# A change to a kernel

A Trainium2 kernel in raw Bass. Each change is traced through the code before it is run; then its result is given, and at the end why.

## The kernel

This version passes the check below. Parts that the changes do not touch are left out, as marked.

~~~python
from contextlib import ExitStack
import numpy as np
import concourse.bass as bass
from concourse import mybir
P = 128
NB = 32
NS = 8
NTOK = NB * P
SCALE = float(1.0 / np.sqrt(8.0))
MDIV = 16.0
# ... lines 11 to 20 stand in the diff
        self.h = handle
        self.n = 0
class Queue:
# ... lines 24 to 26 left out
    def wait(self, toks):
        for t in toks:
            if t is None:
                continue
            s, v = t
            if self.reached.get(id(s), 0) < v:
                self.reached[id(s)] = v
                self._w(s.h, v)
    def _w(self, h, v):
        self.q.append(lambda e: e.wait_ge(h, v))
    def put(self, fn, after=(), sig=None, by=1):
        self.wait(after)
# ... lines 39 to 43 left out
        self.q.append(lambda e: fn(e).then_inc(h, by))
# ... lines 45 to 48 left out
class Ops:
    def __init__(self):
        self.pe, self.act, self.dve, self.pool, self.sp = Queue(), Queue(), Queue(), Queue(), Queue()
    def mm(self, out, lhsT, rhs, start=True, stop=True, after=(), sig=None):
        return self.pe.put(lambda e: e.matmul(out, lhsT, rhs, start=start, stop=stop), after, sig)
    def tr(self, out, in_, ident, after=(), sig=None):
        return self.pe.put(lambda e: e.transpose(out, in_, ident), after, sig)
    def actf(self, out, in_, func, bias=0.0, scale=1.0, after=(), sig=None):
        return self.act.put(lambda e: e.activation(out, in_, func, bias=bias, scale=scale), after, sig)
    def acopy(self, out, in_, after=(), sig=None):
        return self.act.put(lambda e: e.copy(out, in_), after, sig)
    def copy(self, q, out, in_, after=(), sig=None):
        return q.put(lambda e: e.tensor_copy(out, in_), after, sig)
    def tt(self, q, out, a, b, op, after=(), sig=None):
        return q.put(lambda e: e.tensor_tensor(out, a, b, op), after, sig)
    def ts(self, q, out, a, s1, s2, op0, op1, after=(), sig=None):
        if s2 is None:
            return q.put(lambda e: e.tensor_scalar(out, a, s1, None, op0), after, sig)
        return q.put(lambda e: e.tensor_scalar(out, a, s1, s2, op0, op1), after, sig)
    def stt(self, out, a, s, b, op0, op1, after=(), sig=None):
        return self.dve.put(lambda e: e.scalar_tensor_tensor(out, a, s, b, op0, op1), after, sig)
    def red(self, out, in_, op, after=(), sig=None):
        return self.dve.put(lambda e: e.tensor_reduce(out, in_, AX_X, op), after, sig)
    def recip(self, out, in_, after=(), sig=None):
        return self.dve.put(lambda e: e.reciprocal(out, in_), after, sig)
    def memset(self, q, out, v, after=(), sig=None):
# ... lines 75 to 83 stand in the diff
        def sb(name, shape, dt=F32):
            return st.enter_context(nc.sbuf_tensor(name, shape, dt))
        def sem(name):
            return Sem(st.enter_context(nc.semaphore(name)))
        pe_w = sem("pe_w")
        pe_s = sem("pe_s")
        pe_st = sem("pe_st")
        pe_pv = sem("pe_pv")
        ac_w = sem("ac_w")
        ac_e = sem("ac_e")
        dv_w = sem("dv_w")
        dv_m = sem("dv_m")
        pl_w = sem("pl_w")
# ... lines 97 to 103 stand in the diff
        wOl = sb("wOl", [P, P], F16)
        wGh = sb("wGh", [P, 192], F16)
        wGl = sb("wGl", [P, 192], F16)
        wSh = sb("wSh", [64, P], F16)
        wSl = sb("wSl", [64, P], F16)
# ... lines 109 to 113 left out
        TBO = sb("TBO", [P, P])
        TT = sb("TT", [P, 2])
        G2 = sb("G2", [P, 16, 2])
        ones = sb("ones", [1, P])
        small = sb("small", [P, 32])
        ident = cst[:, 0:P]
        XS = [sb(f"XS{i}", [P, 4, P]) for i in range(4)]
        CX = [sb(f"CX{i}", [P, 512]) for i in range(2)]
        CT = [sb(f"CT{i}", [P, 2, 512], F16) for i in range(3)]
        XN = sb("XN", [P, 4, P])
        XT = [sb(f"XT{i}", [P, 2, 512], F16) for i in range(3)]
        F = [sb(f"F{i}", [P, 512]) for i in range(2)]
# ... lines 126 to 132 stand in the diff
        E = [sb(f"E{i}", [P, 512]) for i in range(5)]
        OP = [sb(f"OP{i}", [P, 512]) for i in range(2)]
        R = [sb(f"R{i}", [P, 16, 2]) for i in range(2)]
        RG = [sb(f"RG{i}", [P, 16, 2]) for i in range(2)]
        NR = [sb(f"NR{i}", [P, 16, 2, 8]) for i in range(2)]
# ... lines 138 to 143 stand in the diff
        mv1 = sb("mv1", [P, 4, 2])
        rs1 = sb("rs1", [P, 4])
        st2 = sb("st2", [P, 4, 6])
# ... lines 147 to 153 stand in the diff
        EX1 = sb("EX1", [P, 4, 64])
        SG = sb("SG", [P, 4, 64])
        SC = sb("SC", [P, 4, 64])
# ... lines 157 to 167 left out
        GR = sb("GR", [P, 4, 12])
        G8 = sb("G8", [P, 4, 8])
        PN = sb("PN", [P, 4, 8])
        MS = sb("MS", [P, 4, 64])
        M8 = sb("M8", [P, 4, 8])
        MR = sb("MR", [P, 4, 64])
# ... lines 174 to 180 stand in the diff
        s_w = sem("s_w")
        s_wst = [sem(f"s_wst{i}") for i in range(2)]
        o.dma(SP, wstage[:, 0:640], wA, sig=s_w)
# ... lines 184 to 189 stand in the diff
        s_x = [sem(f"s_x{i}") for i in range(4)]
        s_c = [sem(f"s_c{i}") for i in range(2)]
        x_in, c_in = {}, {}
        x_done, cx_done = {}, {}
        def load(s):
            x_in[s] = o.dma(SP, XS[s % 4][:, :, :], x[4 * s:4 * s + 4].rearrange("b t d -> t b d"),
                            after=[x_done.get(s - 4)], sig=s_x[s % 4])
            c_in[s] = o.dma(SP, CX[s % 2][:, :], ctxT[:, 512 * s:512 * s + 512],
                            after=[cx_done.get(s - 2)], sig=s_c[s % 2])
        load(0)
        load(1)
        wh = o.acopy(wAh[:, :], wstage[:, 0:640], after=[w_in], sig=ac_w)
        wl = o.tt(DV, wAl[:, :], wstage[:, 0:640], wAh[:, :], ALU.subtract, after=[w_in, wh], sig=dv_w)
        wA_ok = [wh, wl]
        woh = o.acopy(wOh[:, :], wstage[:, 640:768], sig=ac_w)
        wgh = o.acopy(wGh[:, :], wstage[:, 768:960], sig=ac_w)
        wol = o.tt(PL, wOl[:, :], wstage[:, 640:768], wOh[:, :], ALU.subtract, after=[w_in, woh], sig=pl_w)
        wgl = o.tt(PL, wGl[:, :], wstage[:, 768:960], wGh[:, :], ALU.subtract, after=[wgh], sig=pl_w)
        wO_ok, wG_ok = [woh, wol], [wgh, wgl]
        wsh = o.acopy(wSh[:, :], wstage[0:64, 960:1088], sig=ac_w)
        wsl = o.tt(PL, wSl[:, :], wstage[0:64, 960:1088], wSh[:, :], ALU.subtract, after=[wsh], sig=pl_w)
        wS_ok = [wsh, wsl]
        for i in range(2):
# ... lines 213 to 219 stand in the diff
            pad_z = o.memset(DV, QB[i][:, :, :, :], 0.0, sig=dv_w)
        on1 = o.memset(PL, ones[:, :], 1.0, sig=pl_w)
        gs_c = o.memset(PL, GS[:, :, 8:12], BIG, sig=pl_w)
        mh_c = o.memset(PL, mh[:, :], -0.5, sig=pl_w)
# ... lines 224 to 230 stand in the diff
        a1 = o.actf(TT[:, :], bcT[:, 208:210], ACT.Tanh, after=[bct], sig=ac_w)
        a2 = o.actf(small[:, 0:16], bcT[:, 192:208], ACT.Exp, scale=-1.0, after=[bct], sig=ac_w)
        a3 = o.actf(gcol[:, 0:1], colT[:, 5:6], ACT.Exp, scale=-1.0, after=[w_in], sig=ac_w)
        d = o.ts(DV, small[:, 0:16], small[:, 0:16], 1.0, None, ALU.add, None, after=[a2], sig=dv_w)
        d2 = o.ts(DV, gcol[:, 0:1], gcol[:, 0:1], 1.0, None, ALU.add, None, after=[a3], sig=dv_w)
        g1 = o.recip(G2[:, :, 1], small[:, 0:16], after=[d], sig=dv_w)
        d3 = o.recip(gcol[:, 1:2], gcol[:, 0:1], after=[d2], sig=dv_w)
        g_ok = o.ts(DV, G2[:, :, 0], G2[:, :, 1], -1.0, 1.0, ALU.mult, ALU.add, after=[g1], sig=dv_w)
        d4 = o.tt(DV, gcol[:, 2:3], colT[:, 4:5], colT[:, 3:4], ALU.subtract, after=[w_in], sig=dv_w)
# ... lines 240 to 244 left out
        tbo = o.ts(DV, TBO[:, :], psD[:, 0:P], TT[:, 0:1], None, ALU.mult, None, after=[t, a1], sig=dv_w)
        psD_free = [tbo]
        bias64 = bcT[:, 128:192]
        free = {"A": psD_free, "C": [], "V": []}
        pad_ok, xt_ok, ct_ok = {}, {}, {}
        s_pad = [sem(f"s_pad{i}") for i in range(2)]
        s_pada = [sem(f"s_pada{i}") for i in range(2)]
        last_st = {}
        last_s = {}
        last_v = {}
        hl_used = {}
# ... lines 256 to 265 left out
                def f():
                    st_["st", b] = o.dve.put(lambda e: e.bn_stats(st1[:, b, :], X[:, b, :]), [x_in[s], rs_done.get(s - 1)], dv_w)
                return f
            def aggr(b):
                def f():
                    st_["mv"] = o.dve.put(lambda e: e.bn_aggr(mv1[:, b, :], st1[:, b, :]), [st_["st", b]], dv_w)
# ... lines 272 to 276 left out
                def f():
                    t = o.ts(DV, XN[:, b, :], X[:, b, :], mv1[:, b, 0:1], rs1[:, b:b + 1], ALU.subtract, ALU.mult,
                             after=[st_["rs"], xtr_done.get(s - 1)], sig=dv_w)
                    st_["xn"] = xn_done[s] = rs_done[s] = t
# ... lines 281 to 287 left out
                def f():
                    for b in (2 * h, 2 * h + 1):
                        t = o.tr(psA[:, 128 * b:128 * b + 128], XN[:, b, :], ident,
                                 after=[st_["xn"], w_in] + free["A"], sig=pe_w)
                    st_["t"] = xtr_done[s] = t
# ... lines 293 to 301 left out
                def f():
                    w = wA_ok + (xt_ok[s] if k < 2 else ct_ok[s]) + free["A"]
                    o.mm(psA[:, :], wAh[:, c0:c0 + P], src[:, 0, :], stop=False, after=w)
                    o.mm(psA[:, :], wAh[:, c0:c0 + P], src[:, 1, :], start=False, stop=False)
# ... lines 306 to 339 left out
        rs_done, xn_done, xtr_done, f_free = {}, {}, {}, [None, None]
        smax = {}
        m_ok = {}
        nS = [0]
        s_m = [sem(f"s_m{i}") for i in range(2)]
# ... lines 345 to 404 left out
        e_free, op_free, op_ok, o_ok = {}, {}, {}, {}
# ... lines 406 to 420 left out
        def otail(b):
# ... lines 422 to 424 left out
                def f():
                    for i in (2 * k, 2 * k + 1):
                        t = o.tr(psC[:, 128 * i:128 * i + 128], OP[b % 2][:, 128 * i:128 * i + 128], ident,
                                 after=[op_ok[b]] + free["C"], sig=pe_w)
                    c["t"] = op_free[b] = t
# ... lines 430 to 443 left out
            def l():
                dst = O[s % 2][:, q, :].rearrange("p (h r) -> p h r", h=16)
                n4 = NR[b % 2]
                o_ok[b] = o.tt(DV, dst, n4[:, :, 0, :], n4[:, :, 1, :], ALU.add,
                               after=[c["n"], otr_done.get(s - 2)], sig=dv_w)
            return [(3, g(0)), (4, g(1)), (5, h), (6, k), (7, l)]
        c_rg, c_nr, otr_done = {}, {}, {}
        of_free, x2_done, xf_free, cw_ok, x1_ok, x2t_ok = [None], {}, [None], {}, {}, {}
        rt = {}
# ... lines 453 to 458 stand in the diff
            def otr(h):
                def f():
                    for b in (2 * h, 2 * h + 1):
                        t = o.tr(psD[:, 128 * b:128 * b + 128], O[s % 2][:, b, :], ident,
                                 after=[o_ok[4 * s + 3]] + free["A"], sig=pe_w)
                    c["t"] = otr_done[s] = t
                return f
            def ots():
                a, b, d = split(psD[:, :], OF[:, :], OT[:, 0, :], OT[:, 1, :], [c["t"], y_done.get(s - 1)], [of_free[0]])
# ... lines 468 to 486 left out
            def stats(b):
                def f():
                    c["st", b] = o.dve.put(lambda e: e.bn_stats(st2[:, b, :], X1[:, 4 * s + b, :]), [x1_ok[s]], dv_w)
                return f
            def aggr(b):
                def f():
                    c["mv"] = o.dve.put(lambda e: e.bn_aggr(mv2[:, b, :], st2[:, b, :]), [c["st", b]], dv_w)
                return f
            def rstd():
                t = o.ts(PL, rs2[:, :], mv2[:, :, 1], EPS, None, ALU.add, None, after=[c["mv"]], sig=pl_w)
# ... lines 497 to 509 stand in the diff
                a, b, d = split(psD[:, :], XF[:, :], X2T[:, s, 0, :], X2T[:, s, 1, :], [c["t"]], [xf_free[0]])
                free["A"] = [a]
                xf_free[0] = d
                x2t_ok[s] = [b, d]
            def logits():
                for b in range(4):
                    d = psD[:, 64 * b:64 * b + 64]
                    sl = slice(128 * b, 128 * b + 128)
# ... lines 518 to 530 left out
                def f():
                    c["sg"] = o.recip(SG[:, b, :], EX1[:, b, :], after=[c["e1"], rt.get("ws")], sig=dv_w)
                    rt["sg"] = c["sg"]
# ... lines 534 to 542 left out
                def f():
                    c[name] = o.tt(DV, out, a, b, op, after=[c[k] for k in after] + [rt.get("gs")], sig=dv_w)
# ... lines 545 to 560 left out
                def f():
                    c["g8", b] = o.dve.put(lambda e: e.max(G8[:, b, :], GS[:, b, :]), [c["gs"]], dv_w)
                return f
            def gmark(b):
                def f():
                    c["gr"] = o.dve.put(lambda e: e.match_replace(GR[:, b, :], G8[:, b, :], GS[:, b, :], -BIG),
                                        [c["g8", b]], dv_w)
                    rt["gr"] = c["gr"]
# ... lines 569 to 578 left out
                def f():
                    c["m8", b] = o.dve.put(lambda e: e.max(M8[:, b, :], MS[:, b, :]), [c["ms"]], dv_w)
                return f
            def emark(b):
                def f():
                    c["mr"] = o.dve.put(lambda e: e.match_replace(MR[:, b, :], M8[:, b, :], MS[:, b, :], -2.0 * BIG),
                                        [c["m8", b]], dv_w)
                return f
            def w1():
                c["ws"] = o.stt(WS[:, :, :].rearrange("p b c -> p (b c)"), MR[:, :, :].rearrange("p b c -> p (b c)"),
                                -2.0 * BIG, SG[:, :, :].rearrange("p b c -> p (b c)"), ALU.is_equal, ALU.mult,
                                after=[c["mr"]], sig=dv_w)
                rt["ws"] = c["ws"]
            def w2():
                c["sm"] = o.red(sm[:, :], WS[:, :, :], ALU.add, after=[c["ws"]], sig=dv_w)
            def w3():
# ... lines 595 to 603 stand in the diff
            plan += [(13 + b // 2, norm(b)) for b in b4] + [(15, xtr(0)), (16, xtr(1)), (17, xts)]
            plan += [(21, logits), (22, expl), (22, r1)] + [(24 + b, r2(b)) for b in b4] + [(28, r2b)]
# ... lines 606 to 646 stand in the diff
            bS, bT = slot // 8, slot // 8 - LAG
            if bS < NB:
                score(bS, g, a)
            if 0 <= bT < NB:
                tscore(bT, g, a)
            elif pvq:
                pv(*pvq.pop(0))
            while due.get(slot):
# ... lines 655 to 741 stand in the diff
                SP.play(e)
            @block.gpsimd
            def _(e):
                PL.play(e)
# ... lines 746 to 754 left out
def layout(inputs):
    I = {k: np.asarray(v) for k, v in inputs.items()}
# ... lines 757 to 760 left out
    W, Wa = I['L0_xattn_Wqkv'], I['L0_xattn_Wqkv_aux']
    b, ba = I['L0_xattn_bqkv'], I['L0_xattn_bqkv_aux']
    wA = np.concatenate([W[:, perm], W[:, 128 + perm], W[:, 256:384], Wa[:, 128 + perm], Wa[:, 256:384]], 1)
    gh = I['L0_xattn_g']
    z = np.zeros(128, np.float32)
    cols = np.stack([b[perm], b[128 + perm], ba[128 + perm], b[256:384], ba[256:384], np.repeat(gh, 8), z, z], 1)
# ... lines 767 to 781 stand in the diff
    from concourse.bass_utils import run_bass_kernel_spmd as _run
    laid = layout(inputs)
    nc = _bacc.Bacc("TRN2", target_bir_lowering=False, num_devices=1)
    arrays, args = {}, []
    for name in _ORDER:
        a = laid[name]
        arrays[f"in_{name}_dram"] = a
        args.append(nc.dram_tensor(f"in_{name}_dram", a.shape, _mybir.dt.from_np(a.dtype), kind="ExternalInput").ap())
    args.append(nc.dram_tensor("out_0_dram", (NB, P, P), F32, kind="ExternalOutput").ap())
# ... lines 791 to 793 left out
~~~

## The check

Each version is built for the chip and then run in the instruction-level simulator with its race detector on. The run must end, and the outputs must be finite and agree with the reference within bounds. A version can fail by a data race, a semaphore race, a deadlock, NaN or inf, wrong values, a read of memory that it has not written, or a refusal by the build. The simulator fills memory that was never written with NaN and refuses most reads of bytes that still belong to an earlier tile.

## Change 1, to the kernel above

~~~diff
--- before.py
+++ after.py
@@ -11,10 +11,19 @@
 EPS = 1e-5
 BIG = 1.0e30
 LAG = 2
+NG = 8
+REG = NTOK + P
+DUMMY = NG * REG
+NBLK = 4 * NTOK // P + NG - 1
+NDV = 12
+TABC = 32 + 2 * NBLK + 19 + 4 * NBLK + NG
+RW = P + NG * 9
 ALU = mybir.AluOpType
 ACT = mybir.ActivationFunctionType
 F32 = mybir.dt.float32
 F16 = mybir.dt.float16
+I32 = mybir.dt.int32
+U32 = mybir.dt.uint32
 AX_X = mybir.AxisListType.X
 class Sem:
     def __init__(self, handle):
@@ -75,9 +84,15 @@
         return q.put(lambda e: e.memset(out, v), after, sig)
     def dma(self, q, out, in_, after=(), sig=None):
         return q.put(lambda e: e.dma_start(out, in_), after, sig, by=16)
+    def scatter(self, dram, idx, src, op, after=(), sig=None):
+        return self.pool.put(lambda e: e.indirect_dma_start(dram, bass.IndirectOffsetOnAxis(idx, 0), src, None,
+                                                            compute_op=op), after, sig, by=16)
+    def reg(self, q, cell, src, lo, hi, after=()):
+        q.put(lambda e: cell.append(e.value_load(src, min_val=lo, max_val=hi)), after)
+        return cell
 def bc(ap, shape):
     return ap.to_broadcast(shape)
-def program(nc, x, ctxT, wA, wO, wG, wSd, cols, row, wEg, wEu, wEd, consts, out):
+def program(nc, x, ctxT, wA, wO, wG, wSd, cols, row, wEg, wEu, wEd, consts, c16, tokc, tabc, out):
     o = Ops()
     PE, AC, DV, PL, SP = o.pe, o.act, o.dve, o.pool, o.sp
     with ExitStack() as st:
@@ -97,7 +112,9 @@
         wstage = sb("wstage", [P, 640 + P + 192 + P])
         WG = sb("WG", [P, 2, 4096], F16)
         wst = [sb(f"wst{i}", [P, 512]) for i in range(2)]
-        cst = sb("cst", [P, P])
+        cst = sb("cst", [P, P + 32])
+        TRI = sb("TRI", [P, 2 * P + 1], F16)
+        TOK = sb("TOK", [P, NB + 1], U32)
         wAh = sb("wAh", [P, 640], F16)
         wAl = sb("wAl", [P, 640], F16)
         wOh = sb("wOh", [P, P], F16)
@@ -126,7 +143,6 @@
         HL = [sb(f"HL{i}", [P, 2, 512], F16) for i in range(3)]
         QB = [sb(f"QB{i}", [P, 4, 4, 512], F16) for i in range(2)]
         KP = [[sb(f"KP{i}_{a}", [P, 4, 512], F16) for a in range(2)] for i in range(2)]
-        mrow = sb("mrow", [1, 512], F16)
         M = [sb(f"M{i}", [P, 32]) for i in range(2)]
         mT = [sb(f"mT{i}", [32, P], F16) for i in range(2)]
         V = [sb(f"V{i}", [P, 16, 2, 32]) for i in range(2)]
@@ -138,6 +154,7 @@
         O = [sb(f"O{i}", [P, 4, P]) for i in range(2)]
         OF = sb("OF", [P, 512])
         OT = sb("OT", [P, 2, 512], F16)
+        mrow = OT[0:1, 0, :]
         XB = sb("XB", [P, 4, P])
         X1 = sb("X1", [P, NB, P])
         st1 = sb("st1", [P, 4, 6])
@@ -147,7 +164,16 @@
         mv2 = sb("mv2", [P, 4, 2])
         rs2 = sb("rs2", [P, 4])
         mh = sb("mh", [P, 4])
-        X2 = sb("X2", [P, 4, P])
+        ROW = [sb(f"ROW{i}", [P, 4, RW]) for i in range(3)]
+        TBC = wstage[0:NG, 0:TABC]
+        PAD = wstage[:, TABC:TABC + RW]
+        GM = [sb(f"GM{i}", [P, 4, 8], F16) for i in range(2)]
+        CU = [sb(f"CU{i}", [P, 4, 8], F16) for i in range(2)]
+        CUT = sb("CUT", [P, 8], F16)
+        KY = sb("KY", [P, 4, 8])
+        K8 = sb("K8", [P, 4, 8])
+        IX = [sb(f"IX{i}", [P, 4, 4], U32) for i in range(3)]
+        CWR = sb("CWR", [P, 8, 9])
         XF = sb("XF", [P, 512])
         X2T = sb("X2T", [P, NS, 2, 512], F16)
         EX = sb("EX", [P, 4, 64])
@@ -174,7 +200,8 @@
         WS = sb("WS", [P, 4, 64])
         sm = sb("sm", [P, 4])
         sr = sb("sr", [P, 4])
-        CW = sb("CW", [P, NB, 64])
+        XD = nc.dram_tensor("xd", (DUMMY + P, RW), F32).ap()
+        ACC = nc.dram_tensor("acc", (NTOK + P, P), F32).ap()
         ps = [st.enter_context(nc.psum_tensor(f"ps{i}", [P, 512], F32)) for i in range(8)]
         psS, psT, psO, psA, psC, psV = ps[0:2], ps[2:4], ps[4], ps[5], ps[6], ps[7]
         psD = psA
@@ -184,6 +211,8 @@
         o.dma(SP, wstage[:, 640:768], wO, sig=s_w)
         o.dma(SP, wstage[:, 768:960], wG, sig=s_w)
         o.dma(SP, cst[:, :], consts, sig=s_w)
+        o.dma(SP, TRI[:, :], c16, sig=s_w)
+        o.dma(SP, TOK[:, :], tokc, sig=s_w)
         o.dma(SP, colT[:, :], cols, sig=s_w)
         o.dma(SP, wstage[0:64, 960:1088], wSd, sig=s_w)
         w_in = o.dma(SP, rowT[:, :], row, sig=s_w)
@@ -213,7 +242,7 @@
             v_z = o.memset(PL, V[i][:, :, :, :], 0.0, sig=pl_w)
             v_z = o.memset(PL, V[i][:, :, 0, 8:9], 1.0, after=[v_z], sig=pl_w)
             v_z = o.memset(PL, V[i][:, :, 1, 17:18], 1.0, after=[v_z], sig=pl_w)
-        m_c = o.memset(PL, mrow[:, :], -MDIV, sig=pl_w)
+        m_c = o.memset(PL, mrow, -MDIV, sig=pl_w)
         for i in range(2):
             for a in range(2):
                 pad_z = o.memset(DV, KP[i][a][:, :, :], 0.0, sig=dv_w)
@@ -224,7 +253,7 @@
         s_mc = sem("s_mc")
         for i in range(2):
             for a in range(2):
-                m_const = o.dma(SP, KP[i][a][96 + a:97 + a, :, :], bc(mrow[:, :].unsqueeze(1), [1, 4, 512]),
+                m_const = o.dma(SP, KP[i][a][96 + a:97 + a, :, :], bc(mrow.unsqueeze(1), [1, 4, 512]),
                                 after=[m_c, pad_z], sig=s_mc)
         t = o.mm(psD[:, 0:210], ones[:, :], rowT[:, :], after=[w_in, on1], sig=pe_w)
         bct = o.copy(DV, bcT[:, :], psD[:, 0:210], after=[t], sig=dv_w)
@@ -453,6 +482,8 @@
         def tail(s):
             c = {}
             Xs = XS[s % 4]
+            row = ROW[s % 3]
+            cells = row[:, :, P:RW].rearrange("p b (g c) -> p b g c", g=8)
             def xb():
                 c["xb"] = o.tt(PL, XB[:, :, :], Xs[:, :, :], bc(TBO[:, :].unsqueeze(1), [P, 4, P]), ALU.add,
                                after=[x_in[s], tbo, x1_ok.get(s - 1)], sig=pl_w)
@@ -497,13 +528,13 @@
                 c["rs"] = o.tt(PL, rs2[:, :], rs2[:, :], mh[:, :], ALU.pow, after=[t], sig=pl_w)
             def norm(b):
                 def f():
-                    c["x2"] = o.ts(DV, X2[:, b, :], X1[:, 4 * s + b, :], mv2[:, b, 0:1], rs2[:, b:b + 1],
-                                   ALU.subtract, ALU.mult, after=[c["rs"], x2tr.get(s - 1)], sig=dv_w)
+                    c["x2"] = o.ts(DV, row[:, b, 0:P], X1[:, 4 * s + b, :], mv2[:, b, 0:1], rs2[:, b:b + 1],
+                                   ALU.subtract, ALU.mult, after=[c["rs"], x2tr.get(s - 3), sc_ok.get(s - 3)], sig=dv_w)
                 return f
             def xtr(h):
                 def f():
                     for b in (2 * h, 2 * h + 1):
-                        t = o.tr(psD[:, 128 * b:128 * b + 128], X2[:, b, :], ident, after=[c["x2"]] + free["A"], sig=pe_w)
+                        t = o.tr(psD[:, 128 * b:128 * b + 128], row[:, b, 0:P], ident, after=[c["x2"]] + free["A"], sig=pe_w)
                     c["t"] = x2tr[s] = t
                 return f
             def xts():
@@ -595,9 +626,54 @@
                 c["sm"] = o.ts(DV, sm[:, :], sm[:, :], 0.4, 0.4e-20, ALU.mult, ALU.add, after=[c["sm"]], sig=dv_w)
             def w4():
                 c["sr"] = o.recip(sr[:, :], sm[:, :], after=[c["sm"]], sig=dv_w)
+            def w4b():
+                c["sr"] = o.ts(DV, sr[:, :], sr[:, :], TT[:, 1:2], None, ALU.mult, None, after=[c["sr"], a1], sig=dv_w)
             def w5():
-                cw_ok[s] = o.tt(DV, CW[:, 4 * s:4 * s + 4, :], WS[:, :, :], bc(sr[:, :].unsqueeze(2), [P, 4, 64]), ALU.mult,
-                                after=[c["sr"]], sig=dv_w)
+                cw_ok[s] = o.tt(DV, cells[:, :, :, 0:8], WS[:, :, :].rearrange("p b (g i) -> p b g i", g=8),
+                                bc(sr[:, :].unsqueeze(2).unsqueeze(3), [P, 4, 8, 8]), ALU.mult,
+                                after=[c["sr"], sc_ok.get(s - 3)], sig=dv_w)
+            def dest():
+                t = TOK[:, 4 * s:4 * s + 4].unsqueeze(2).unsqueeze(3)
+                c["id"] = o.copy(PL, cells[:, :, :, 8:9].bitcast(U32), bc(t, [P, 4, 8, 1]), after=[w_in, sc_ok.get(s - 3)], sig=pl_w)
+            def picked():
+                c["gm"] = o.ts(DV, GM[s % 2][:, :, :], GR[:, :, 0:8], -BIG, None, ALU.is_equal, None,
+                               after=[c["gr"], pos_done.get(s - 2)], sig=dv_w)
+                rt["gm"] = c["gm"]
+            def cum(k):
+                def f():
+                    w = [c["gm"], pos_done.get(s - 2), rt.get("cu"), cu_z]
+                    if k == 0 and s > 0:
+                        a, b = CU[(s - 1) % 2][:, 3, :], GM[(s - 1) % 2][:, 3, :]
+                    elif k > 0:
+                        a, b = CU[s % 2][:, k - 1, :], GM[s % 2][:, k - 1, :]
+                    else:
+                        rt["cu"] = cu_z
+                        return
+                    rt["cu"] = o.tt(DV, CU[s % 2][:, k, :], a, b, ALU.add, after=w, sig=dv_w)
+                return f
+            def pos():
+                d = psV[:, 384:416]
+                o.mm(d, TRI[:, 0:P], GM[s % 2][:, :, :], stop=False, after=[c["gm"], rt["cu"], w_in] + free["V"])
+                c["po"] = pos_done[s] = o.mm(d, TRI[:, P:2 * P], CU[s % 2][:, :, :], start=False, sig=pe_w)
+            def key1():
+                c["ky"] = o.tt(DV, KY[:, :, :], psV[:, 384:416].rearrange("p (b g) -> p b g", b=4),
+                               cst[:, P:P + 32].rearrange("p (b g) -> p b g", b=4), ALU.add,
+                               after=[c["po"], rt.get("k8")], sig=dv_w)
+                free["V"] = free["V"] + [c["ky"]]
+            def key2():
+                c["ky"] = o.tt(DV, KY[:, :, :], KY[:, :, :], GM[s % 2][:, :, :], ALU.mult, after=[c["ky"]], sig=dv_w)
+            def kmax(b):
+                def f():
+                    c["k8"] = rt["k8"] = o.dve.put(lambda e: e.max(K8[:, b, :], KY[:, b, :]), [c["ky"], rt.get("ix")], dv_w)
+                return f
+            def index():
+                c["ix"] = rt["ix"] = o.ts(DV, IX[s % 3][:, :, :], K8[:, :, 0:4], -1.0, None, ALU.add, None,
+                                          after=[c["k8"], sc_ok.get(s - 3)], sig=dv_w)
+            def send(b, k):
+                def f():
+                    sc_ok[s] = o.scatter(XD, IX[s % 3][:, b, k:k + 1], row[:, b, :], ALU.bypass,
+                                         after=[c["ix"], cw_ok[s], c["id"], c["x2"]], sig=s_sc[s % 3])
+                return f
             b4 = range(4)
             plan = [(0, xb), (0, otr(0)), (1, otr(1)), (2, ots), (5, y(0)), (6, y(1)), (7, x1)]
             plan += [(8 + b // 2, stats(b)) for b in b4] + [(10, aggr(b)) for b in b4] + [(11, rstd)]
@@ -606,41 +682,100 @@
             plan += [(29 + i, d) for i, d in enumerate(duels)] + [(39, gsum)]
             plan += [(40 + b // 2, gmax(b)) for b in b4] + [(42 + b // 2, gmark(b)) for b in b4] + [(44, pen), (45, mask)]
             plan += [(46 + b // 2, emax(b)) for b in b4] + [(48 + b // 2, emark(b)) for b in b4]
-            return plan + [(50, w1), (51, w2), (52, w3), (53, w4), (54, w5)]
-        y_done, x2tr = {}, {}
+            plan += [(45, picked), (45, dest)] + [(46 + k // 2, cum(k)) for k in b4] + [(50, pos), (51, key1), (52, key2)]
+            plan += [(50, w1), (51, w2), (52, w3), (53, w4), (53, w4b), (54, w5)]
+            plan += [(53 + b // 2, kmax(b)) for b in b4] + [(55, index)]
+            return plan + [(56 + 3 * (4 * b + k) // 2, send(b, k)) for b in b4 for k in b4]
+        y_done, x2tr, sc_ok, pos_done = {}, {}, {}, {}
+        s_sc = [sem(f"s_sc{i}") for i in range(3)]
+        cu_z = o.memset(DV, CU[0][:, 0, :], 0.0, sig=dv_w)
         WU, WD = [QB[i][:, :, :, :].rearrange("p a b c -> p (a b c)").rearrange("p (h c) -> p h c", h=2) for i in range(2)]
-        wst_used, we_ok = {}, []
+        wst_used, w_got, we_ok = {}, {}, {}
         def wload(i):
             k, c = divmod(i, 8)
             src = (wEg, wEu, wEd)[k][:, 512 * c:512 * c + 512]
-            return o.dma(SP, wst[i % 2][:, :], src, after=[wst_used.get(i - 2)], sig=s_wst[i % 2])
+            w_got[i] = o.dma(SP, wst[i % 2][:, :], src, after=[wst_used.get(i - 2)], sig=s_wst[i % 2])
         def wsplit(i):
             k, c = divmod(i, 8)
             dst = [(WG, WU, WD)[k][:, p, :] for p in range(2)]
             sl = slice(512 * c, 512 * c + 512)
-            h = o.acopy(dst[0][:, sl], wst[i % 2][:, :], after=[w_got[i], last_st.get(NB - 1)], sig=ac_w)
-            wst_used[i] = o.tt(PL, dst[1][:, sl], wst[i % 2][:, :], dst[0][:, sl], ALU.subtract, after=[w_got[i], h], sig=pl_w)
-            we_ok[:] = [h, wst_used[i]]
-        w_got = {}
+            q, sg = ((PL, pl_w), (DV, dv_w), (DV, dv_w))[k] if i % 2 else ((PL, pl_w), (DV, dv_w), (PL, pl_w))[k]
+            free_q = [None, last_st.get(27), last_st.get(31)][k]
+            h = o.acopy(dst[0][:, sl], wst[i % 2][:, :], after=[w_got[i], free_q], sig=ac_w)
+            wst_used[i] = o.tt(q, dst[1][:, sl], wst[i % 2][:, :], dst[0][:, sl], ALU.subtract, after=[w_got[i], h], sig=sg)
+            we_ok[k, i % 2] = wst_used[i]
+        SA, HA, HTA = F, CX, HL[0:2]
+        RA = [XN[:, :, :], XS[0][:, :, :]]
+        s_sh = [sem(f"s_sh{i}") for i in range(2)]
+        sh_dma, sh = {}, {}
+        def shared(s):
+            c = {}
+            i = s % 2
+            up, tr, dn = psS[i], psT[i], (psO, psC)[i]
+            quiet = [smax[8 * NB - 1], e_free[8 * NB - 1], op_ok[NB - 1], f_free[0], f_free[1], cx_done[NS - 1],
+                     hl_used[0], hl_used[1], hl_used[2], c_nr[NB - 1]]
+            v = up[:, :].rearrange("p (b c) -> p b c", b=4)
+            def a():
+                for b in range(4):
+                    sl = slice(128 * b, 128 * b + 128)
+                    xh, xl = X2T[:, s, 0, sl], X2T[:, s, 1, sl]
+                    o.mm(v[:, b, :], xh, wGh[:, 64:192], stop=False, after=x2t_ok[s] + wG_ok + quiet + [sh.get(("h", s - 2))])
+                    o.mm(v[:, b, :], xh, wGl[:, 64:192], start=False, stop=False)
+                    c["t"] = o.mm(v[:, b, :], xl, wGh[:, 64:192], start=False, sig=pe_w)
+            def b():
+                sv, hv = SA[i][:, 0:256].rearrange("p (b c) -> p b c", b=4), HA[i][:, 0:256].rearrange("p (b c) -> p b c", b=4)
+                c["s"] = o.actf(sv, v[:, :, 0:64], ACT.Silu, after=[c["t"], sh.get(("h", s - 2))] + quiet, sig=ac_w)
+                c["h"] = sh["h", s] = o.tt(DV, hv, sv, v[:, :, 64:128], ALU.mult,
+                                           after=[c["s"], sh.get(("t", s - 2))] + quiet, sig=dv_w)
+            def t():
+                for b in range(4):
+                    c["t"] = sh["t", s] = o.tr(tr[0:64, 128 * b:128 * b + 128], HA[i][:, 64 * b:64 * b + 64], ident,
+                                               after=[c["h"], sh.get(("l", s - 2))], sig=pe_w)
+            def d():
+                hi, lo = HTA[i][0:64, 0, :], HTA[i][0:64, 1, :]
+                c["hi"] = o.acopy(hi, tr[0:64, :], after=[c["t"], sh.get(("y", s - 2))], sig=ac_w)
+                c["lo"] = sh["l", s] = o.tt(DV, lo, tr[0:64, :], hi, ALU.subtract, after=[c["hi"]], sig=dv_w)
+            def y():
+                for b in range(4):
+                    sl = slice(128 * b, 128 * b + 128)
+                    hh, hl = HTA[i][0:64, 0, sl], HTA[i][0:64, 1, sl]
+                    o.mm(dn[:, sl], hh, wSh[:, :], stop=False, after=[c["hi"], c["lo"], sh.get(("x", s - 2))] + wS_ok)
+                    o.mm(dn[:, sl], hh, wSl[:, :], start=False, stop=False)
+                    c["y"] = sh["y", s] = o.mm(dn[:, sl], hl, wSh[:, :], start=False, sig=pe_w)
+            def x():
+                r = RA[i]
+                c["x"] = sh["x", s] = o.stt(r, dn[:, :].rearrange("p (b d) -> p b d", b=4), TT[:, 1:2], X1[:, 4 * s:4 * s + 4, :],
+                                            ALU.mult, ALU.add, after=[c["y"], sh_dma.get(s - 2), x_done[4]] + quiet, sig=dv_w)
+                sh_dma[s] = o.dma(SP, ACC[512 * s:512 * s + 512, :].rearrange("(b t) d -> t b d", b=4), r,
+                                  after=[c["x"]], sig=s_sh[i])
+            return [(0, a), (1, b), (3, t), (4, d), (6, y), (7, x)]
         due = {}
+        s_tb = sem("s_tb")
+        w_gone = [wl, wol, wgl, wsl, wh, woh, wgh, wsh, tbo]
+        tb_in = o.dma(SP, TBC, tabc, after=w_gone, sig=s_tb)
         def at(slot, plan):
             for d, f in plan:
                 due.setdefault(slot + d, []).append(f)
+        def later(slot, f, *args):
+            at(slot, [(0, lambda: at(slot, f(*args)))])
         for d, f in front(0):
             f()
         order = [(g, a) for g in range(4) for a in range(2)]
         for s in range(1, NS):
             if s + 1 < NS:
                 at(32 * (s - 1), [(0, (lambda s: lambda: load(s))(s + 1))])
-            at(32 * (s - 1), [(0, (lambda s: lambda: at(32 * (s - 1), front(s)))(s))])
+            later(32 * (s - 1), front, s)
         at(0, [(d, f) for d, f in vproj(-1)])
         for b in range(NB):
             at(8 * (b + LAG - 1), vproj(b))
             at(8 * (b + LAG + 1), otail(b))
         for s in range(NS):
             at(8 * (4 * s + LAG + 5), tail(s))
-        for i in range(8):
-            at(8 + 20 * i, [(0, (lambda i: lambda: w_got.__setitem__(i, wload(i)))(i)), (5, (lambda i: lambda: wsplit(i))(i))])
+        wslot = [8 + 20 * i for i in range(8)] + [256 + 2 * i for i in range(8)] + [281 + 3 * i for i in range(8)]
+        for i in range(24):
+            at(wslot[i], [(0, (lambda i: lambda: wload(i))(i)), (5 if i < 8 else 1, (lambda i: lambda: wsplit(i))(i))])
+        for s in range(NS - 1):
+            later(282 + 4 * s, shared, s)
         slot = 0
         while due or slot < 8 * (NB + LAG):
             g, a = order[slot % 8]
@@ -655,87 +790,174 @@
                 due[slot].pop(0)()
             due.pop(slot, None)
             slot += 1
-        psG, psU, psH, psY = ps[0:2], ps[2:4], ps[4:6], ps[6:8]
-        SS, HC = E[0:3], [F[0], F[1], OF]
-        HT = [HL[0], HL[1], HL[2]]
-        YO = [XN[:, 0, :], XN[:, 1, :]]
-        ax = [cw_ok[NS - 1], x1_ok[NS - 1], hl_used[0], hl_used[2], f_free[0], f_free[1], of_free[0], e_free[max(e_free)]]
-        ss_ok, hm_ok, hc_ok, ht_hi, ht_lo, up_ok, tr_ok, dn_ok, y_ok = {}, {}, {}, {}, {}, {}, {}, {}, {}
-        s_out = [sem(f"s_out{i}") for i in range(2)]
-        o_out = {}
-        blocks = [(t, g) for t in range(NB) for g in range(9)]
+        for d, f in shared(NS - 1):
+            f()
+        tb = TBC[:, :]
+        TAB = KP[0][0][:, :, :].rearrange("p g t -> p (g t)").bitcast(I32)[0:1, 0:4 * NBLK + NG]
+        I1, I128 = tb[:, 32:32 + NBLK], tb[:, 32 + NBLK:32 + 2 * NBLK]
+        q0 = 32 + 2 * NBLK
+        cbase, cg, tri8, eye8, one8 = tb[:, q0:q0 + 1], tb[:, q0 + 1:q0 + 2], tb[:, q0 + 2:q0 + 10], tb[:, q0 + 10:q0 + 18], tb[:, q0 + 18:q0 + 19]
+        crow = TBC[0:1, q0 + 19:q0 + 19 + 4 * NBLK + NG]
+        sc8 = small[0:8, :]
+        TW = E[3][0:8, :], E[4][0:8, :]
+        n8, nb8, before, st8, end8, c1, c2 = [sc8[:, i:i + 1] for i in range(7)]
+        cnt = rt["cut"] = o.tt(DV, CUT[:, :], CU[1][:, 3, :], GM[1][:, 3, :], ALU.add, after=[rt["cu"], rt["gm"]], sig=dv_w)
+        e_done = [e_free[8 * NB - 1]]
+        bank = psS[0]
+        quiet = [sh["h", 6], sh["h", 7]]
+        one = TRI[:, 2 * P:2 * P + 1]
+        o.mm(bank[0:8, 0:1], CUT[:, :], one, after=[cnt] + quiet)
+        t = o.mm(bank[0:8, 1:2], CU[1][:, 0, :], one, sig=pe_w)
+        t = o.copy(DV, sc8[:, 0:3:2], bank[0:8, 0:2], after=[t], sig=dv_w)
+        CM = TW[0][:, 0:32]
+        t2 = o.ts(DV, CM, tb[:, 0:32], n8, None, ALU.is_lt, None, after=[t, tb_in] + e_done, sig=dv_w)
+        t2 = o.red(nb8, CM, ALU.add, after=[t2], sig=dv_w)
+        t3 = o.mm(bank[0:8, 2:3], tri8, nb8, after=[t2], sig=pe_w)
+        t3 = o.copy(DV, st8, bank[0:8, 2:3], after=[t3], sig=dv_w)
+        t4 = o.tt(DV, end8, st8, nb8, ALU.add, after=[t3], sig=dv_w)
+        t5 = o.stt(c1, st8, -128.0, cbase, ALU.mult, ALU.add, after=[t3], sig=dv_w)
+        t6 = o.stt(c2, st8, 128.0, before, ALU.mult, ALU.add, after=[t3], sig=dv_w)
+        IN = TW[1][:, 0:NBLK]
+        W4 = [TW[1][:, NBLK * (i + 1):NBLK * (i + 2)] for i in range(2)] + [TW[0][:, NBLK * i:NBLK * (i + 1)] for i in range(2)]
+        W5 = TW[0][:, 2 * NBLK:2 * NBLK + 8]
+        t = o.ts(DV, IN, I1, st8, None, ALU.is_ge, None, after=[t4], sig=dv_w)
+        t = o.stt(IN, I1, end8, IN, ALU.is_lt, ALU.mult, after=[t], sig=dv_w)
+        o.stt(W4[0], I128, c1, IN, ALU.add, ALU.mult, after=[t, t5], sig=dv_w)
+        o.ts(DV, W4[1], IN, cg, None, ALU.mult, None, sig=dv_w)
+        t = o.ts(DV, W4[2], I1, st8, -1.0, ALU.is_equal, ALU.add, sig=dv_w)
+        o.tt(DV, W4[2], W4[2], IN, ALU.mult, after=[t], sig=dv_w)
+        t = o.ts(DV, W4[3], I128, 128.0, c2, ALU.add, ALU.is_gt, after=[t6], sig=dv_w)
+        o.tt(DV, W4[3], W4[3], IN, ALU.mult, after=[t], sig=dv_w)
+        t = o.ts(DV, W5, eye8, n8, None, ALU.mult, None, sig=dv_w)
+        o.mm(bank[0:1, 0:2 * NBLK], one8, TW[1][:, NBLK:3 * NBLK], after=[t])
+        t = o.mm(psS[1][0:1, 0:2 * NBLK + NG], one8, TW[0][:, 0:2 * NBLK + NG], sig=pe_w)
+        o.tt(DV, TAB[:, 0:2 * NBLK], bank[0:1, 0:2 * NBLK], crow[:, 0:2 * NBLK], ALU.add, after=[t], sig=dv_w)
+        tab = o.tt(DV, TAB[:, 2 * NBLK:], psS[1][0:1, 0:2 * NBLK + NG], crow[:, 2 * NBLK:], ALU.add, sig=dv_w)
+        def entry(k, n):
+            return TAB[0:1, NBLK * k + n:NBLK * k + n + 1]
+        pz = o.memset(PL, PAD[:, :], 0.0, after=w_gone, sig=pl_w)
+        pz2 = o.copy(PL, PAD[:, P:RW].rearrange("p (g c) -> p g c", g=8)[:, :, 8:9].bitcast(U32),
+                     bc(TOK[:, NB:NB + 1].unsqueeze(1), [P, 8, 1]), after=[pz, w_in], sig=pl_w)
+        s_pd = sem("s_pd")
+        o.dma(SP, ACC[NTOK:NTOK + P, :], PAD[:, 0:P], after=[pz2], sig=s_pd)
+        pd = o.dma(SP, XD[DUMMY:DUMMY + P, :], PAD[:, :], after=[pz2], sig=s_pd)
+        for g in range(NG):
+            r = o.reg(SP, [], entry(4, g), 0, g * REG + NTOK, after=[tab])
+            pd = SP.put((lambda r: lambda e: e.dma_start(XD[bass.ds(r[0], P), :], PAD[:, :]))(r), [pz2], s_pd, by=16)
+        psG, psU, psH, psX, psY = ps[0:2], ps[2:4], ps[4:6], ps[6], ps[7]
+        SS, HC, HT = E[0:3], [F[0], F[1], OF, CX[0]], HL
+        XR = [XS[1][:, i, :] for i in range(4)]
+        YO = [XS[2][:, i, :] for i in range(4)] + [XS[3][:, i, :] for i in range(4)]
+        XH = [XT[2][:, :, 128 * i:128 * i + 128] for i in range(4)]
+        ax = [tab, sh["x", 7], sh["x", 6], sh["y", 7], x1_ok[NS - 1], x_done[NS - 1], last_v[NB - 1], of_free[0], c_nr[NB - 1],
+              e_free[8 * NB - 1], free["V"][-1], free["V"][0], xf_free[0], cw_ok[NS - 1]] + free["A"]
+        s_xr = [sem(f"s_xr{i}") for i in range(4)]
+        s_y = [sem(f"s_y{i}") for i in range(2)]
+        xr_in, xt2, xh_ok, xl_ok, ss_ok, hm_ok, hc_ok, up_ok, tr_ok = {}, {}, {}, {}, {}, {}, {}, {}, {}
+        ht_hi, ht_lo, dn_ok, y_ok, sc2 = {}, {}, {}, {}, {}
+        def rows(n):
+            r = o.reg(SP, [], entry(0, n), 0, DUMMY)
+            gr = o.reg(SP, [], entry(1, n), 0, NG - 1)
+            late = o.reg(SP, [], entry(3, n), 0, 1)
+            w = ax if n < 4 else []
+            SP.wait([pd, sc_ok[NS - 2], sc_ok[NS - 3]])
+            h = s_sc[(NS - 1) % 3].h
+            v4 = sc_ok[NS - 4][1]
+            SP.q.append(lambda e: e.wait_ge(h, late[0] * (sc_ok[NS - 1][1] - v4) + v4))
+            SP._w(xt_free(n)[0].h, xt_free(n)[1])
+            SP.put(lambda e: e.dma_start(XR[n % 4], XD[bass.ds(r[0], P), 0:P]), w + [xt2.get(n - 4)], s_xr[n % 4], by=16)
+            xr_in[n] = SP.put(lambda e: e.dma_start(CWR[:, n % 8, :], XD[bass.ds(r[0], P), bass.ds(gr[0] * 9 + P, 9)]),
+                              [sc2.get(n - 8), hc_ok.get(n - 8)], s_xr[n % 4], by=16)
+        def xt_free(n):
+            return xt2.get(n - 4) or tab
+        def xturn(n):
+            d = psX[:, 128 * (n % 4):128 * (n % 4) + 128]
+            xt2[n] = o.tr(d, XR[n % 4], ident, after=[xr_in[n], xl_ok.get(n - 4)] + (ax if n < 4 else []), sig=pe_w)
+            hi, lo = XH[n % 4][:, 0, :], XH[n % 4][:, 1, :]
+            xh_ok[n] = o.acopy(hi, d, after=[xt2[n], up_ok.get((n - 4, 1))] + (ax if n < 4 else []), sig=ac_w)
+            xl_ok[n] = o.tt(DV, lo, d, hi, ALU.subtract, after=[xh_ok[n]], sig=dv_w)
         def up(n):
-            t, g = blocks[n]
-            s, q = divmod(t, 4)
-            xh, xl = X2T[:, s, 0, 128 * q:128 * q + 128], X2T[:, s, 1, 128 * q:128 * q + 128]
-            w = x2t_ok[s] + we_ok + [hm_ok.get(n - 2)] + (ax if n < 2 else [])
+            xh, xl = XH[n % 4][:, 0, :], XH[n % 4][:, 1, :]
+            r = o.reg(PE, [], entry(1, n), 0, NG - 1, after=[tab])
+            w = [xh_ok[n], xl_ok[n], hm_ok.get(n - 2)] + (ax + list(we_ok.values()) + [x2t_ok[NS - 1][0]] if n < 2 else [])
             for k, bank in ((0, psG[n % 2]), (1, psU[n % 2])):
-                if g < 8:
-                    d = bank[:, :]
-                    wh, wl = [(WG, WU)[k][:, p, 512 * g:512 * g + 512] for p in range(2)]
-                else:
-                    d = bank[:, 0:64]
-                    wh, wl = wGh[:, 64 + 64 * k:128 + 64 * k], wGl[:, 64 + 64 * k:128 + 64 * k]
-                o.mm(d, xh, wh, stop=False, after=w)
-                o.mm(d, xh, wl, start=False, stop=False)
-                up_ok[n, k] = o.mm(d, xl, wh, start=False, sig=pe_w)
+                W = (WG, WU)[k]
+                def m(x, p, start, after=(), sig=None):
+                    def f(e):
+                        return e.matmul(bank[:, :], x, W[:, p, bass.ds(r[0] * 512, 512)], start=start, stop=sig is not None)
+                    return PE.put(f, after, sig)
+                m = (lambda bank, W: lambda x, p, start, after=(), sig=None: PE.put(
+                    lambda e: e.matmul(bank[:, :], x, W[:, p, bass.ds(r[0] * 512, 512)], start=start, stop=sig is not None),
+                    after, sig))(bank, W)
+                m(xh, 0, True, w)
+                m(xh, 1, False)
+                up_ok[n, k] = m(xl, 0, False, (), pe_w)
         def mid(n):
-            t, g = blocks[n]
-            c = 512 if g < 8 else 64
-            ss_ok[n] = o.actf(SS[n % 3][:, 0:c], psG[n % 2][:, 0:c], ACT.Silu, after=[up_ok[n, 0], hm_ok.get(n - 3)] + ax, sig=ac_w)
-            hm_ok[n] = hc_ok[n] = o.tt(DV, HC[n % 3][:, 0:c], SS[n % 3][:, 0:c], psU[n % 2][:, 0:c], ALU.mult,
-                                       after=[up_ok[n, 1], ss_ok[n], tr_ok.get(n - 3)] + ax, sig=dv_w)
-            if g < 8:
-                v = HC[n % 3][:, :].rearrange("p (e f) -> p e f", e=8)
-                hc_ok[n] = o.tt(PL, v, v, bc(CW[:, t, 8 * g:8 * g + 8].unsqueeze(2), [P, 8, 64]), ALU.mult,
-                                after=[hm_ok[n]] + ax, sig=pl_w)
+            w = ax if n < 4 else []
+            ss_ok[n] = o.actf(SS[n % 3][:, :], psG[n % 2][:, :], ACT.Silu, after=[up_ok[n, 0], hm_ok.get(n - 3)] + w, sig=ac_w)
+            hm_ok[n] = o.tt(DV, HC[n % 4][:, :], SS[n % 3][:, :], psU[n % 2][:, :], ALU.mult,
+                            after=[up_ok[n, 1], ss_ok[n], tr_ok.get(n - 4)] + w, sig=dv_w)
+            v = HC[n % 4][:, :].rearrange("p (e f) -> p e f", e=8)
+            q, sg = (DV, dv_w) if n < NDV else (PL, pl_w)
+            hc_ok[n] = o.tt(q, v, v, bc(CWR[:, n % 8, 0:8].unsqueeze(2), [P, 8, 64]), ALU.mult,
+                            after=[hm_ok[n], xr_in[n]], sig=sg)
         def turn(n):
-            t, g = blocks[n]
             bank = psH[n % 2]
-            w = [hc_ok[n], ht_lo.get(n - 2)]
-            if g < 8:
-                for i in range(4):
-                    tr_ok[n] = o.tr(bank[:, 128 * i:128 * i + 128], HC[n % 3][:, 128 * i:128 * i + 128], ident, after=w, sig=pe_w)
-                v, hi, lo = bank[:, :], HT[n % 3][:, 0, :], HT[n % 3][:, 1, :]
-            else:
-                tr_ok[n] = o.tr(bank[0:64, 0:128], HC[n % 3][:, 0:64], ident, after=w, sig=pe_w)
-                v, hi, lo = bank[0:64, 0:128], HT[n % 3][0:64, 0, 0:128], HT[n % 3][0:64, 1, 0:128]
-            ht_hi[n] = o.acopy(hi, v, after=[tr_ok[n], dn_ok.get(n - 3)], sig=ac_w)
-            ht_lo[n] = o.tt(DV, lo, v, hi, ALU.subtract, after=[ht_hi[n]], sig=dv_w)
+            for i in range(4):
+                tr_ok[n] = o.tr(bank[:, 128 * i:128 * i + 128], HC[n % 4][:, 128 * i:128 * i + 128], ident,
+                                after=[hc_ok[n], ht_lo.get(n - 2)], sig=pe_w)
+            hi, lo = HT[n % 3][:, 0, :], HT[n % 3][:, 1, :]
+            ht_hi[n] = o.acopy(hi, bank[:, :], after=[tr_ok[n], dn_ok.get(n - 3)], sig=ac_w)
+            ht_lo[n] = o.tt(DV, lo, bank[:, :], hi, ALU.subtract, after=[ht_hi[n]], sig=dv_w)
         def down(n):
-            t, g = blocks[n]
-            d = psY[t % 2][:, 0:P]
-            w = [ht_hi[n], ht_lo[n], y_ok.get(t - 2)]
-            if g < 8:
-                for i in range(4):
-                    hh, hl = HT[n % 3][:, 0, 128 * i:128 * i + 128], HT[n % 3][:, 1, 128 * i:128 * i + 128]
-                    sl = slice(128 * (4 * g + i), 128 * (4 * g + i) + 128)
-                    o.mm(d, hh, WD[:, 0, sl], start=g == 0 and i == 0, stop=False, after=w)
-                    o.mm(d, hh, WD[:, 1, sl], start=False, stop=False)
-                    dn_ok[n] = o.mm(d, hl, WD[:, 0, sl], start=False, stop=False, sig=pe_w)
-            else:
-                hh, hl = HT[n % 3][0:64, 0, 0:P], HT[n % 3][0:64, 1, 0:P]
-                o.mm(d, hh, wSh[:, :], start=False, stop=False, after=w + wS_ok)
-                o.mm(d, hh, wSl[:, :], start=False, stop=False)
-                dn_ok[n] = o.mm(d, hl, wSh[:, :], start=False, stop=True, sig=pe_w)
-                y_ok[t] = o.stt(YO[t % 2], d, TT[:, 1:2], X1[:, t, :], ALU.mult, ALU.add,
-                                after=[dn_ok[n], o_out.get(t - 2)], sig=dv_w)
-                o_out[t] = o.dma(SP, out[t], YO[t % 2], after=[y_ok[t]], sig=s_out[t % 2])
-        for i in range(8, 24):
-            w_got[i] = wload(i)
-            if i >= 9:
-                wsplit(i - 1)
-        wsplit(23)
-        N = len(blocks)
-        for n in range(N + 3):
-            if n < N:
+            d = psY[:, 128 * (n % 4):128 * (n % 4) + 128]
+            r = o.reg(PE, [], entry(1, n), 0, NG - 1)
+            w = [ht_hi[n], ht_lo[n], y_ok.get(n - 4)]
+            for i in range(4):
+                for h, p in ((0, 0), (0, 1), (1, 0)):
+                    x = HT[n % 3][:, h, 128 * i:128 * i + 128]
+                    start, stop = (i, h, p) == (0, 0, 0), (i, h) == (3, 1)
+                    f = (lambda x, i, p, start, stop: lambda e: e.matmul(
+                        d, x, WD[:, p, bass.ds(r[0] * 512 + 128 * i, 128)], start=start, stop=stop))(x, i, p, start, stop)
+                    t = PE.put(f, w, pe_w if stop else None)
+                    w = []
+            dn_ok[n] = t
+            y_ok[n] = o.acopy(YO[n % 8], d, after=[dn_ok[n], sc2.get(n - 8)], sig=ac_w)
+        tick = NR[0][0:1, 0, 0, 0:1]
+        tk_z = o.memset(PL, tick, 0.0, after=[o_ok[NB - 2]], sig=pl_w)
+        def add(n):
+            PL.wait([pd, pz2, sh_dma[NS - 1], sh_dma[NS - 2]] if n == 0 else [sc2.get(n - 2)])
+            if n in (1, 2):
+                PL.wait([sc2[n - 1]])
+            elif n > 2:
+                first = o.reg(PL, [], entry(2, n), 0, 1, after=[tab])
+                s1, v1 = sc2[n - 1]
+                PL.q.append(lambda e: e.wait_ge(s1.h, first[0] * 16 + (v1 - 16)))
+                o.tt(PL, tick, tick, tick, ALU.bypass)
+            sc2[n] = o.scatter(ACC, CWR[:, n % 8, 8:9].bitcast(U32), YO[n % 8], ALU.add, after=[y_ok[n], xr_in[n]], sig=s_y[n % 2])
+        for n in range(3):
+            rows(n)
+        xturn(0)
+        for n in range(NBLK + 4):
+            if n < NBLK:
+                if n + 3 < NBLK:
+                    rows(n + 3)
                 up(n)
                 mid(n)
-            if 1 <= n < N + 1:
-                turn(n - 1)
-            if 2 <= n < N + 2:
-                down(n - 2)
-        SP.wait([o_out[NB - 1], o_out[NB - 2]])
+                if n + 1 < NBLK:
+                    xturn(n + 1)
+            if 2 <= n < NBLK + 2:
+                turn(n - 2)
+            if 3 <= n < NBLK + 3:
+                down(n - 3)
+            if n >= 4:
+                add(n - 4)
+        s_o = sem("s_o")
+        for i in range(4):
+            t = o.dma(SP, out[8 * i:8 * i + 8].rearrange("b (t u) d -> (b t) (u d)", u=8),
+                      ACC[1024 * i:1024 * i + 1024, :].rearrange("(t u) d -> t (u d)", u=8),
+                      after=[sc2[NBLK - 1], sc2[NBLK - 2]], sig=s_o)
+        SP.wait([t])
         with nc.Block() as block:
             @block.sync
             def _(e):
@@ -767,15 +989,32 @@
     row = np.concatenate([I['L0_xattn_bo'], I['L0_ffn_gate_bias'], gh,
                           I['g_xattn'], I['g_ffn']])[None]
     wG = np.concatenate([I['L0_ffn_gate_w'].T, I['L0_ffn_Ws_gate'], I['L0_ffn_Ws_up']], 1)
-    consts = np.eye(128, dtype=np.float32)
+    g8, blk = np.arange(NG), np.arange(NBLK)
+    consts = np.concatenate([np.eye(128), np.tile(g8 * REG + 1, (128, 4))], 1).astype(np.float32)
+    c16 = np.concatenate([np.triu(np.ones((128, 128)), 1), np.ones((128, 129))], 1).astype(np.float16)
+    tokc = (np.arange(128)[:, None] + 128 * np.arange(NB + 1)[None]).astype(np.uint32)
+    tabc = np.zeros((NG, TABC), np.float32)
+    tabc[:, 0:32] = 128 * np.arange(32)
+    tabc[:, 32:32 + NBLK] = blk
+    tabc[:, 32 + NBLK:32 + 2 * NBLK] = 128 * blk
+    q = 32 + 2 * NBLK
+    tabc[:, q] = g8 * REG - DUMMY
+    tabc[:, q + 1] = g8
+    tabc[:, q + 2:q + 10] = np.triu(np.ones((8, 8)), 1)
+    tabc[:, q + 10:q + 18] = np.eye(8)
+    tabc[:, q + 18] = 1.0
+    q += 19
+    tabc[0, q:q + NBLK] = DUMMY
+    tabc[0, q + 2 * NBLK:q + 3 * NBLK] = 1.0
+    tabc[0, q + 4 * NBLK:q + 4 * NBLK + 8] = g8 * REG
     return dict(
         x=c(I['x']), ctxT=c(I['ctx_1024'].reshape(4096, 128).T), wA=c(wA), wO=c(I['L0_xattn_Wo']), wG=c(wG),
         wSd=c(I['L0_ffn_Ws_down']), cols=c(cols), row=c(row),
         wEg=c(I['L0_ffn_We_gate'].transpose(1, 0, 2).reshape(128, 4096)),
         wEu=c(I['L0_ffn_We_up'].transpose(1, 0, 2).reshape(128, 4096)),
         wEd=c(I['L0_ffn_We_down'].reshape(32, 128, 128).transpose(1, 0, 2).reshape(128, 4096)),
-        consts=c(consts))
-_ORDER = ["x", "ctxT", "wA", "wO", "wG", "wSd", "cols", "row", "wEg", "wEu", "wEd", "consts"]
+        consts=c(consts), c16=c(c16), tokc=c(tokc), tabc=c(tabc))
+_ORDER = ["x", "ctxT", "wA", "wO", "wG", "wSd", "cols", "row", "wEg", "wEu", "wEd", "consts", "c16", "tokc", "tabc"]
 def kernel(**inputs):
     import concourse.bacc as _bacc
     from concourse import mybir as _mybir
~~~

### Trace

1. Hunks in order.
- Constants: NG=8, REG=4096+128=4224, DUMMY=33792, NBLK=128+7=135, TABC=32+270+19+540+8=869, RW=128+72=200.
- Ops: `scatter` (indirect DMA on Pool, +16) and `reg` (value_load).
- Buffers: `cst` wider; TRI, TOK, ROW[3], GM, CU, CUT, KY, K8, IX, CWR new. `mrow` is now a view of OT. TBC and PAD are views of `wstage`. X2 and CW are gone. XD and ACC are in DRAM.
- tail(s): rows go to ROW[s%3], and picked/cum/pos/key1/key2/kmax/index/send are added, with psV columns 384:416 and `s_sc[s%3]`.
- Weights: all 24 splits now sit in slots. `shared(s)` uses psS, psT, psO, psC.
- Table: TAB in KP[0][0], built in E[3], E[4] and `small`.
- Block loop: 135 blocks over psG, psU, psH, psX=ps[6], psY=ps[7]; scatter-add into ACC; final copy to `out`.
- layout: consts, c16, tokc, tabc.

2. Space. Added bytes per partition: ROW 9600, cst 128, TRI 514, TOK 132, GM 128, CU 128, CUT 16, KY 128, K8 128, IX 192, CWR 288, total 11282. Removed: X2 2048, CW 8192, mrow 1024, total 11264. The net is about 18 bytes. In `wstage` (1088 columns) TBC ends at 869 and PAD at 1069, which fits.

3. Is `wstage` reused too soon? TBC's DMA has `after=w_gone`, naming every split reader (wl, wol, wgl, wsl, wh, woh, wgh, wsh). The PAD memset has the same list. Closed. For `mrow` in OT, the DMA into KP reads it, and `ots` of tail 0 is emitted from slot 58 after O's transposes, which follow scores over KP. The line that makes scores wait for `m_const` is left out.

4. Position arithmetic. TRI is strictly upper, so `TRI[:,0:P]` gives the picks on lower partitions. CU[k]=CU[k-1]+GM[k-1], summed by the all-ones part, gives earlier tiles. CU reaches at most 31, exact in F16. cst adds g*REG+1, `key2` zeroes unpicked groups, and `max` brings the four positive keys first. `index` subtracts 1. Values stay below 2^24. s=0, k=0 uses `cu_z`; s=1, k=0 reads CU[0][:,3] and GM[0][:,3]. Does picked(s+1) overwrite GM that cum(0) of s still reads? Both are on the Vector queue with the read first, `picked` waits `c["gr"]`, whose Vector count comes after that read, and `pos_done.get(s-2)` covers the PE reader. Closed.

5. psV. `pos` waits `free["V"]`, and `key1` appends itself to that list. pos falls at slots 106+32s and key1 one later. Could a vproj matmul be emitted between them? The plan of vproj is left out, so this stays undecided.

6. ROW and `s_sc`. send issues 16 scatters per s on `s_sc[s%3]`, 256 increments. norm, w5 and dest wait `sc_ok.get(s-3)`, the full total of the same semaphore, so rounds on one semaphore never overlap. The last send is at tail+78; kmax ends at +54, index is at +55, w5 at +54. Each send waits ix, cw_ok, id and x2. Closed.

7. Weight splits. k=1 writes QB[0] from slot 257 after `last_st.get(27)` (tscore ends at slot 239). k=2 writes QB[1] from 282 after `last_st.get(31)` (slot 271). Each `wst` refill waits `wst_used[i-2]`; i=8 at 256 has i=6 split at 133. `we_ok[k, i%2]` keeps the last of each parity and queue. Closed.

8. shared(s). At slot 282 the last otail plan (272+7) has been emitted, so `c_nr[31]` exists. x2t_ok[6] is emitted at 265. Banks psS, psT, psO/psC alternate by i and each stage waits its s-2 reader. The ACC DMA waits `c["x"]`, and r is reused after `sh_dma.get(s-2)`. Closed.

9. The table. n8, nb8=ceil(n/128), and st8, the exclusive prefix through `tri8`. Entry 0 is IN*(128n-128st+g*REG-DUMMY)+DUMMY, that is g*REG+128(n-st), or DUMMY for unused blocks. At most 128+7=135 blocks arise. Entry 2 is 1 for a group's first block and for dummies. Entry 3 is 1 when the block passes the count before tile 28, read from CU[1][:,0]. TW[1] uses 405 columns, TW[0] 278, TAB 548 of 1024 int32. Each dependent Vector read waits its producer. The matmuls wait W5, whose dv_w count comes after all W4 writes. Closed.

10. Unwritten XD rows? Pads write 128 rows at g*REG+count_g and at DUMMY; `rows` waits `pd`, the tenth DMA's total of 160. Slab 7 shares `s_sc[1]` with slab 4, so late=0 waits v4 and late=1 waits v4+256. Slabs 5 and 6 are waited in full. Closed.

11. Buffers of the loop. rows(n+3) waits xt2[n-1], hc_ok[n-5] and sc2[n-5], all emitted by iteration n-1. HC (4), HT (3), SS (3) and YO (8) wait for n-4, n-3, n-3 and n-8. In the first trips `ax` covers the old owners; at n=134 no rows call remains and the tail iterations finish turn, down and add.

12. psX: xturn(n+1) writes the bank that ACT and DVE read for n, waiting only `xl_ok.get(n-3)`. However, up(n) precedes it on PE and waits `xl_ok[n]`. The Trainium skill's page on PSUM asks for guarding by bank and quadrant, and that is met here.

13. psY: down(n+1) waits `y_ok.get(n-3)`, while the ACT copy y_ok[n] reads another column range of that bank. Neither ht_hi[n+1] (issued before y_ok[n] on ACT) nor hc_ok orders it. While `up` and `xturn` still run in the loop, PE runs six 512-column matmuls, an X transpose and four H transposes between them, well above one 128-column copy. There an overlap in time is unlikely, but the order is not carried by a semaphore.

14. Scatter-add. Tokens within a block are distinct, pads naming 4096+p. add(n) waits sc2[n-2] always and sc2[n-1] when `first` is 1. A non-first block shares its group with n-1, so the tokens are disjoint and n-1 has no pads. ACC is filled before add(0) through `sh_dma`. Closed.

15. `o.tt(PL, tick, tick, tick, ALU.bypass)` has neither wait nor signal, and tk_z is not waited directly. Successive trips touch one cell on partition 0, so one Q7 core serves them in its own order; the skill's GPSIMD page warns only about different cores. The value is unused. A strict detector might still object.

16. Output. Four DMAs wait sc2[134] and sc2[133], which cover both parities; SP waits the last total. Closed.

17. Weighing. The arithmetic, table bounds and reuse waits close. Residual doubts remain, among them psY's bank order (step 13), ranked first, and the tick cell (step 15); neither is certain to be met. The riskiest new access is the dynamic XD read against slab 7's scatter, closed by `wait_ge(h, late[0] * (sc_ok[NS - 1][1] - v4) + v4)`. A pass is expected.

Verdict before the run: it passes the check (chance of passing: 64 in 100).

### Result

The version was refused by the build.

~~~text
AssertionError: tensor_tensor on nc.gpsimd: bypass with in0 dt.float32, in1 dt.float32 and out dt.float32 has no Pool-engine datapath: with a floating-point out the Pool engine runs only pow, or add, subtract and mult on floating-point inputs (neuron-cc: NCC_IBIR766 "the Pool engine only supports pow/add/subtract/mult for float TensorTensor", or NCC_IXCG966 / NCC_IXCG083 when in0 is a 32- or 64-bit integer); use nc.vector.tensor_tensor
  line 965, in program: @block.gpsimd
  line 967, in _: PL.play(e)
  line 57, in play: fn(e)
  line 72, in <lambda>: return q.put(lambda e: e.tensor_tensor(out, a, b, op), after, sig)
~~~

## Why change 1 failed

Another version passed the same check. Against the failing version:

~~~diff
--- before.py
+++ after.py
@@ -872,7 +872,7 @@
             return xt2.get(n - 4) or tab
         def xturn(n):
             d = psX[:, 128 * (n % 4):128 * (n % 4) + 128]
-            xt2[n] = o.tr(d, XR[n % 4], ident, after=[xr_in[n], xl_ok.get(n - 4)] + (ax if n < 4 else []), sig=pe_w)
+            xt2[n] = o.tr(d, XR[n % 4], ident, after=[xr_in[n], xl_ok.get(n - 1)] + (ax if n < 4 else []), sig=pe_w)
             hi, lo = XH[n % 4][:, 0, :], XH[n % 4][:, 1, :]
             xh_ok[n] = o.acopy(hi, d, after=[xt2[n], up_ok.get((n - 4, 1))] + (ax if n < 4 else []), sig=ac_w)
             xl_ok[n] = o.tt(DV, lo, d, hi, ALU.subtract, after=[xh_ok[n]], sig=dv_w)
@@ -912,7 +912,7 @@
         def down(n):
             d = psY[:, 128 * (n % 4):128 * (n % 4) + 128]
             r = o.reg(PE, [], entry(1, n), 0, NG - 1)
-            w = [ht_hi[n], ht_lo[n], y_ok.get(n - 4)]
+            w = [ht_hi[n], ht_lo[n], y_ok.get(n - 1)]
             for i in range(4):
                 for h, p in ((0, 0), (0, 1), (1, 0)):
                     x = HT[n % 3][:, h, 128 * i:128 * i + 128]
@@ -924,7 +924,7 @@
             dn_ok[n] = t
             y_ok[n] = o.acopy(YO[n % 8], d, after=[dn_ok[n], sc2.get(n - 8)], sig=ac_w)
         tick = NR[0][0:1, 0, 0, 0:1]
-        tk_z = o.memset(PL, tick, 0.0, after=[o_ok[NB - 2]], sig=pl_w)
+        rt["tick"] = o.memset(PL, tick, 0.0, after=[o_ok[NB - 2]], sig=pl_w)
         def add(n):
             PL.wait([pd, pz2, sh_dma[NS - 1], sh_dma[NS - 2]] if n == 0 else [sc2.get(n - 2)])
             if n in (1, 2):
@@ -933,7 +933,7 @@
                 first = o.reg(PL, [], entry(2, n), 0, 1, after=[tab])
                 s1, v1 = sc2[n - 1]
                 PL.q.append(lambda e: e.wait_ge(s1.h, first[0] * 16 + (v1 - 16)))
-                o.tt(PL, tick, tick, tick, ALU.bypass)
+                rt["tick"] = o.tt(PL, tick, tick, tick, ALU.add, after=[rt.get("tick")], sig=pl_w)
             sc2[n] = o.scatter(ACC, CWR[:, n % 8, 8:9].bitcast(U32), YO[n % 8], ALU.add, after=[y_ok[n], xr_in[n]], sig=s_y[n % 2])
         for n in range(3):
             rows(n)
~~~

The refused instruction is `o.tt(PL, tick, tick, tick, ALU.bypass)` in `add(n)`. It is queued on `PL` for every n above 2, and `tick` is `NR[0][0:1, 0, 0, 0:1]`, a float32 cell. `o.tt` turns it into `e.tensor_tensor(out, a, b, op)` on the Pool engine. While `PL.play(e)` replays the Pool queue, the builder checks operation and dtypes. With a floating-point output it accepts only pow, or add, subtract and mult on floating-point inputs. `bypass` is none of these, so the assertion stops the build. The rule comes from the message.

The repair's fourth hunk changes the operation to `ALU.add`, which the message names as allowed. That cures the refusal itself. The same hunk adds `after=[rt.get("tick")]` and `sig=pl_w`, and the third hunk stores the memset's token in `rt["tick"]`, so the first add waits for the zero and each later add for the one before it. Those waits answer a different matter, the unordered accesses to the cell; legality needed only the operation. Hunks 1 and 2 tighten PSUM bank ordering and have no part in this message.

On a chip. The build refuses this version, so no program exists and nothing reaches a chip.

The trace in hindsight. Step 15 went wrong. It quoted `o.tt(PL, tick, tick, tick, ALU.bypass)` and examined only waits, signal and cores, never whether Pool can run `bypass` on float32 operands. The printed line gives engine and operation; `sb`'s default `dt=F32` gives the dtype. The other Pool `tt` calls printed use subtract, add, mult and pow, so `bypass` was the one new operation to question.

Step 13's doubt is real in the code: `down` waited `y_ok.get(n - 4)` while `y_ok[n]` reads the same bank `psY`. The passing version waits `y_ok.get(n - 1)`, so it lacks that gap. Whether the failing version would have met a conflict there is not run. Step 12 held that `up(n)` waits `xl_ok[n]` before `xturn(n+1)` on PE, which the printed order supports; the repair makes that wait explicit.

Step 15's doubt about the unordered cell was also sound, and the passing version closes it. Step 11 said `rows(n+3)` waits `xt2[n-1]`, `hc_ok[n-5]` and `sc2[n-5]`, which recounts correctly.

Step 2 added wrongly: its listed sizes sum to 11382 bytes per partition, not 11282, so the net growth is 118 bytes and not about 18. That slip has no part in the refusal.

To carry over. For each instruction added on Pool, check the operation against the operand dtypes as well as its ordering: by this message, a `tensor_tensor` with floating-point output there runs only pow, or add, subtract and mult on floating-point inputs. A result that is never used does not exempt an instruction.
